# A change to a kernel

A Trainium2 kernel in raw Bass. Each change is traced through the code before it is run; then its result is given, and at the end why.

## The inputs

The reference program's inputs, by name, type and shape:

~~~text
x: float32 [8, 128, 512]
itok_B_2_6: int32 [8]
itok_B_0_2: int32 [8]
L0_cond_W_gate: float32 [1376, 512]
L0_cond_W_up: float32 [1376, 512]
L0_cond_W_down: float32 [512, 1376]
L0_cond_A_gate: float32 [1, 16, 16, 512]
L0_cond_B_gate: float32 [1, 16, 1376, 16]
L0_cond_A_up: float32 [1, 16, 16, 512]
L0_cond_B_up: float32 [1, 16, 1376, 16]
L0_cond_A_down: float32 [1, 16, 16, 1376]
L0_cond_B_down: float32 [1, 16, 512, 16]
L1_cond_W: float32 [512, 512]
L1_cond_lora_A: float32 [5, 512, 32]
L1_cond_lora_B_w: float32 [512, 32]
~~~

## The kernel

This version passes the check below. Parts that the changes do not touch are left out, as marked.

~~~python
from contextlib import ExitStack
import concourse.bass as bass
from concourse import mybir
from concourse.bass import OrderedEngineSet
F32 = mybir.dt.float32
F32R = mybir.dt.float32r
I32 = mybir.dt.int32
ALU = mybir.AluOpType
ACT = mybir.ActivationFunctionType
P = 128
SEQS = 8
TOK = SEQS * P
HALF = 512
HALVES = TOK // HALF
PER_HALF = HALF // P
H = 512
# ... lines 17 to 23 stand in the diff
PAIRS_OF_SEQS = SEQS // 2
STACK = 3 * GROUP
ADAPTERS = 16
LABELERS = 5
LORA_SCALE = 0.5
X_PIECES = HC + 1
PIECES = HC
PAIRS = (FC - 1) // 2
# ... lines 32 to 34 left out
def gated_lora_mlp_then_lora_linear(nc, x_t, sequence_indices, own, w_gate_up, w_down, w_one, a_gate_up, a_down, a_one,
                                    b_gate_up, b_down, b_one, out_t):
    with ExitStack() as ctx:
        def sb(name, shape, dt):
            return ctx.enter_context(nc.sbuf_tensor(name, shape, dt))
        def sem(name):
            return ctx.enter_context(nc.semaphore(name))
        x_hi = sb("x_hi", [P, HC, TOK], F32R)
        x_lo = sb("x_lo", [P, HC, TOK], F32R)
        x_full = sb("x_full", [P, HC, TOK], F32)
        act_hi = sb("act_hi", [P, FC, TOK], F32R)
        act_lo = sb("act_lo", [P, FC, TOK], F32R)
        w_raw = sb("w_raw", [P, 2, 2 * H], F32)
        w_hi = sb("w_hi", [P, 2, 2 * H], F32R)
        w_lo = sb("w_lo", [P, 2, 2 * H], F32R)
        b_raw = sb("b_raw", [P, 2, PAIRS_OF_SEQS * 2 * P], F32)
        b_stack = sb("b_stack", [STACK, 2, PAIRS_OF_SEQS * 2 * P], F32R)
# ... lines 52 to 70 stand in the diff
        a_one_lo = a_late[:, A1:2 * A1].rearrange("p (k c) -> p k c", k=HC)
        b_one_stack = a_late[0:STACK, 2 * A1:2 * A1 + H]
        b_down_raw = b_raw[0:STACK, :, :].rearrange("p a (b c) -> p (a b) c", c=H)
        b_down_stack = b_stack[:, :, :].rearrange("p a (b c) -> p (a b) c", c=H)
        a_one_raw = b_raw[:, 0, 0:A1]
        b_one_raw = b_raw[0:STACK, 1, 0:H]
        x_loaded = [sem(f"x_loaded{i}") for i in range(X_PIECES)]
        w0_loaded = [sem(f"w0_loaded{k}") for k in range(HC)]
        w_loaded = [sem(f"w_loaded{s}") for s in range(2)]
        down_loaded = [sem(f"down_loaded{s}") for s in range(2)]
        one_loaded = [sem(f"one_loaded{k}") for k in range(HC)]
# ... lines 82 to 87 stand in the diff
        b_loaded = sem("b_loaded")
        b_down_loaded = sem("b_down_loaded")
        b_one_loaded = sem("b_one_loaded")
# ... lines 91 to 94 left out
        t_full_ready = sem("t_full_ready")
        w_hi_ready = sem("w_hi_ready")
        w_lo_ready = sem("w_lo_ready")
        down_hi_ready = sem("down_hi_ready")
# ... lines 99 to 106 stand in the diff
        a_one_lo_ready = sem("a_one_lo_ready")
        b_hi_ready = sem("b_hi_ready")
        b_ready = sem("b_ready")
# ... lines 110 to 113 left out
        t_done = sem("t_done")
        t_hi_ready = sem("t_hi_ready")
        t_again_ready = sem("t_again_ready")
# ... lines 117 to 119 left out
        t_lo_ready = sem("t_lo_ready")
        gate_done = sem("gate_done")
        gate_up_done = sem("gate_up_done")
        silu_done = sem("silu_done")
        mult_done = sem("mult_done")
        act_hi_ready = sem("act_hi_ready")
# ... lines 126 to 132 left out
        out_ready = sem("out_ready")
        stored = sem("stored")
        block = ctx.enter_context(nc.Block())
# ... lines 136 to 145 stand in the diff
                _, values = nc.values_load_multi_w_load_instructions(
                    idx[0:1, t, :], engines=OrderedEngineSet([sp.engine]), min_val=0, max_val=n - 1,
                    skip_runtime_bounds_check_because="VectorE has brought them into the range")
                return values
            def load_gate_up(f, slot):
                sp.dma_start(w_raw[:, slot, :], w_gate_up[bass.ds(f, 1), :, :].rearrange("a p n -> (a p) n")).then_inc(w_loaded[slot], 16)
            def load_b(pair, seq, chunks=2):
                for b in range(SEQS):
                    sp.dma_start(b_raw[b % 2:STACK:2, 0:chunks, b // 2 * 2 * P:(b // 2 + 1) * 2 * P],
                                 b_gate_up[bass.ds(seq[b], 1), bass.ds(pair, 1), :, 0:chunks, :]
                                 .rearrange("i f p c n -> (i f p) c n")).then_inc(b_loaded, 16)
            def load_down(f, slot):
                sp.dma_start(w_raw[:, 1, slot * H:(slot + 1) * H],
                             w_down[bass.ds(f, 1), :, :].rearrange("a p n -> (a p) n")).then_inc(down_loaded[slot], 16)
            def load_one(k, slot, half):
                sp.dma_start(w_raw[:, slot, half * H:(half + 1) * H], w_one[k * P:(k + 1) * P, :]).then_inc(one_loaded[k], 16)
            piece = 2 * H // PIECES
            i = 0
            for k in range(HC):
                sp.dma_start(w_raw[:, 0, k * piece:(k + 1) * piece],
                             w_gate_up[0, :, k * piece:(k + 1) * piece]).then_inc(w0_loaded[k], 16)
                for tok in x_pieces[k]:
                    sp.dma_start(x_full[:, k, tok], x_t[k * P:(k + 1) * P, tok]).then_inc(x_loaded[i], 16)
# ... lines 169 to 203 stand in the diff
            for b in range(SEQS):
                sp.dma_start(b_down_raw[b % 2:STACK:2, b // 2, :],
                             b_down[bass.ds(seq[b], 1), :, :].rearrange("i p n -> (i p) n")).then_inc(b_down_loaded, 16)
            for f in (2, 3):
                sp.wait_ge(down_lo_ready, f - 1)
                load_down(f, f % 2)
            label = indices(1, LABELERS)
            sp.wait_ge(b_down_ready, 1)
            for b in range(SEQS):
                sp.dma_start(a_one_raw[:, b * P:(b + 1) * P],
                             a_one[bass.ds(label[b], 1), :, :].rearrange("i p n -> (i p) n")).then_inc(a_one_loaded, 16)
            sp.dma_start(b_one_raw, b_one).then_inc(b_one_loaded, 16)
            with sp.Fori(2, PAIRS) as pair:
                for s in range(2):
                    sp.wait_ge(down_lo_ready, 2 * pair + s - 1)
                    load_down(2 * pair + s, s)
            sp.wait_ge(down_lo_ready, FC - 2)
            load_down(FC - 1, 0)
            sp.wait_ge(down_lo_ready, FC - 1)
            load_one(2, 1, 1)
            sp.wait_ge(down_lo_ready, FC)
            load_one(3, 1, 0)
            for i, (o, tok) in enumerate(out_pieces):
                sp.wait_ge(out_ready, i + 1)
                sp.dma_start(out_t[o * P:(o + 1) * P, tok], x_full[:, o, tok]).then_inc(stored, 16)
            sp.wait_ge(stored, 16 * len(out_pieces))
        @block.gpsimd
        def _(pool):
            def b_lo(f, slot):
                pool.wait_ge(b_hi_ready, f + 1)
# ... lines 234 to 240 stand in the diff
            b_lo(FC - 1, 0)
            pool.wait_ge(b_down_hi_ready, 1)
            last = b_down_stack[2 * GROUP:STACK, :, :]
            nc.gpsimd.tensor_tensor(last, b_down_raw[2 * GROUP:STACK, :, :], last.bitcast(F32), ALU.subtract).then_inc(b_down_ready, 1)
            pool.wait_ge(b_down_ready, 1)
            pool.wait_ge(t_again_ready, 3)
            pool.wait_ge(t_lo_ready, 3)
            pool.wait_ge(mult_done, FC)
            for k in range(HC):
                nc.gpsimd.tensor_tensor(x_full[:, k, :], x_hi[:, k, :].bitcast(F32), x_lo[:, k, :].bitcast(F32),
# ... lines 251 to 253 left out
            last = b_one_stack[2 * GROUP:STACK, :]
            nc.gpsimd.tensor_tensor(last, b_one_raw[2 * GROUP:STACK, :], last.bitcast(F32), ALU.subtract).then_inc(b_one_ready, 1)
        def in_stack(part, j):
            rows = t_stack[GROUP * part:GROUP * (part + 1), :].rearrange("p (n c) -> p n c", n=HALVES)
            return rows[:, :, j * P:(j + 1) * P]
        def t_of_sequences(j):
# ... lines 260 to 269 stand in the diff
            return ap_of_columns.rearrange("p f (q h r s) -> p f q h r s", h=2, r=RANK, s=2)[:, :, :, part, :, s]
        t_banks = psum[:, bank_of(HC - 1):bank_of(HC - 1) + 2, :]
        @block.scalar
        def _(act):
            piece = 2 * H // PIECES
            def hi_of_weights(loads, f, slot):
                act.wait_ge(w_loaded[slot], loads)
                nc.scalar.copy(w_hi[:, slot, :], w_raw[:, slot, :]).then_inc(w_hi_ready, 1)
            def hi_of_b(pair, slot):
                act.wait_ge(b_loaded, 16 * SEQS * (pair + 1))
                nc.scalar.copy(b_stack[:, slot, :], b_raw[0:STACK, slot, :]).then_inc(b_hi_ready, 1)
            def hi_of_tile(hi, raw, ready):
                nc.scalar.copy(hi, raw).then_inc(ready, 1)
            def hi_of_t(use, g):
                act.wait_ge(t_full_ready, use + 1)
# ... lines 285 to 303 stand in the diff
                cols = slice(k * piece, (k + 1) * piece)
                nc.scalar.copy(w_hi[:, 0, cols], w_raw[:, 0, cols]).then_inc(w_hi_ready, 1)
                for tok in x_pieces[k]:
# ... lines 307 to 337 stand in the diff
                nc.scalar.copy(w_hi[:, 1, cols], w_raw[:, 1, cols]).then_inc(down_hi_ready, 1)
            def hi_of_one(k, slot, half):
                act.wait_ge(one_loaded[k], 16)
                cols = slice(half * H, (half + 1) * H)
                nc.scalar.copy(w_hi[:, slot, cols], w_raw[:, slot, cols]).then_inc(one_hi_ready, 1)
            act.wait_ge(gate_up_done, FC - 1)
# ... lines 344 to 351 stand in the diff
            hi_of_one(0, 0, 0)
            hi_of_one(1, 0, 1)
            hi_of_t(2, 0)
            with act.Fori(1, PAIRS) as pair:
                for s in range(2):
                    act.wait_ge(down_step_done, 2 * pair + s - 1)
                    hi_of_down(2 * pair + s, 16 * (pair + 1), s)
            act.wait_ge(down_step_done, FC - 2)
            hi_of_down(FC - 1, 16 * (PAIRS + 1), 0)
            act.wait_ge(a_one_loaded, 16 * SEQS)
            nc.scalar.copy(a_one_hi.rearrange("p k (b c) -> p k b c", b=SEQS),
                           a_one_raw.rearrange("p (b k c) -> p k b c", b=SEQS, k=HC)).then_inc(a_one_hi_ready, 1)
            act.wait_ge(b_one_loaded, 16)
            nc.scalar.copy(b_one_stack, b_one_raw).then_inc(b_one_hi_ready, 1)
            act.wait_ge(down_step_done, FC - 1)
            hi_of_one(2, 1, 1)
            for c in range(HC):
                act.wait_ge(x1_ready, c + 1)
                nc.scalar.copy(x_hi[:, c, :], x_full[:, c, :]).then_inc(x1_hi_ready, 1)
# ... lines 371 to 373 left out
        @block.vector
        def _(dve):
            piece = 2 * H // PIECES
# ... lines 377 to 387 stand in the diff
            def lo_of_last_t():
                for j in range(PER_HALF):
                    dve.wait_ge(t_one_hi_ready, j + 1)
# ... lines 391 to 407 stand in the diff
                for t, n in ((0, ADAPTERS), (1, LABELERS)):
                    last = nc.vector.tensor_scalar(idx_wrap[:, t, :], idx_raw[:, t, :], 0, n, ALU.is_lt, ALU.mult)
                last.then_inc(idx_step, 1)
# ... lines 411 to 413 left out
                for t, n in ((0, ADAPTERS), (1, LABELERS)):
# ... lines 415 to 417 left out
            for k in range(HC):
                dve.wait_ge(w_hi_ready, k + 1)
                cols = slice(k * piece, (k + 1) * piece)
                lo(w_lo[:, 0, cols], w_raw[:, 0, cols], w_hi[:, 0, cols], w_lo_ready)
                for tok in x_pieces[k]:
                    dve.wait_ge(x_hi_ready, i + 1)
                    lo(x_lo[:, k, tok], x_full[:, k, tok], x_hi[:, k, tok], x_lo_ready)
                    i += 1
# ... lines 426 to 455 stand in the diff
                lo(w_lo[:, 1, cols], w_raw[:, 1, cols], w_hi[:, 1, cols], down_lo_ready)
            def lo_of_one(k, slot, half):
                dve.wait_ge(one_hi_ready, k + 1)
                cols = slice(half * H, (half + 1) * H)
# ... lines 460 to 470 stand in the diff
            dve.wait_ge(t_down_left, 1)
            nc.vector.tensor_tensor(t_full[0], t_full[0], t_full[1], ALU.add).then_inc(t_full_ready, 1)
            lo_of_t(2, 0)
            with dve.Fori(1, PAIRS) as pair:
                lo_of_down(2 * pair, 0)
                lo_of_down(2 * pair + 1, 1)
            lo_of_down(FC - 1, 0)
            dve.wait_ge(a_one_hi_ready, 1)
            lo(a_one_lo.rearrange("p k (b c) -> p k b c", b=SEQS), a_one_raw.rearrange("p (b k c) -> p k b c", b=SEQS, k=HC),
               a_one_hi.rearrange("p k (b c) -> p k b c", b=SEQS), a_one_lo_ready)
            lo_of_one(2, 1, 1)
            def add_x(c):
                dve.wait_ge(down_done, c + 1)
                dve.wait_ge(x_full_ready, c + 1)
                at = psum[:, bank_of(c):bank_of(c) + 2, :].rearrange("p n c -> p (n c)")
                nc.vector.tensor_tensor(x_full[:, c, :], at, x_full[:, c, :], ALU.add).then_inc(x1_ready, 1)
# ... lines 487 to 496 left out
            for i, (o, tok) in enumerate(out_pieces):
                dve.wait_ge(out_done, HALVES * o + tok.start // HALF + 1)
                at = psum[:, bank_of(o) + tok.start // HALF, tok.start % HALF:(tok.stop - 1) % HALF + 1]
                nc.vector.tensor_tensor(x_full[:, o, tok], at, x_full[:, o, tok], ALU.add).then_inc(out_ready, 1)
        @block.tensor
        def _(pe):
            def product(out, w_parts, v_parts, first):
                (w_h, w_l), (v_h, v_l) = w_parts, v_parts
                for w, v in ((w_h, v_h), (w_h, v_l), (w_l, v_h)):
                    for n in range(HALVES):
                        mm = nc.tensor.matmul(out[:, n, :], w, v[:, n * HALF:(n + 1) * HALF],
                                              start=first and w is w_h and v is v_h, stop=False)
                return mm
            def t_product(out, a_h, a_l, v_h, v_l, k, first, last):
                for n in range(HALVES):
                    cols = slice(n * P, (n + 1) * P)
                    tok = slice(n * HALF, (n + 1) * HALF)
                    for w, v in ((a_h, v_h), (a_h, v_l), (a_l, v_h)):
                        mm = nc.tensor.matmul(out[:, n, :], w[:, k, cols], v[:, k, tok],
                                              start=first and w is a_h and v is v_h, stop=last and w is a_l)
                return mm
            def adapters(out, stack_of, t):
                for q in range(PAIRS_OF_SEQS):
                    n, j = divmod(q, 2)
# ... lines 521 to 543 stand in the diff
            pe.wait_ge(w_hi_ready, 1)
            for n, tok in enumerate(x_pieces[0]):
                pe.wait_ge(x_hi_ready, n + 1)
                for w, v in ((w_hi, x_hi), (w_lo, x_hi), (w_hi, x_lo)):
                    if n == 0 and w is w_lo:
# ... lines 549 to 555 stand in the diff
                pe.wait_ge(w_hi_ready, k + 1)
# ... lines 557 to 579 stand in the diff
            pe.wait_ge(a_down_lo_ready, 2)
            pe.wait_ge(act_lo_ready, FC - 1)
            for f in range(FC):
                if f == FC - 1:
                    pe.wait_ge(act_lo_ready, FC)
# ... lines 585 to 611 stand in the diff
            pe.wait_ge(down_hi_ready, FC)
            pe.wait_ge(down_lo_ready, FC)
            pe.wait_ge(t_again_ready, 3)
            pe.wait_ge(t_lo_ready, 3)
            pe.wait_ge(b_down_ready, 1)
            for c in range(HC):
                down_chunk(FC - 1, 0, c)
                adapters(banks(c), lambda q: b_down_stack[:, q, c * P:(c + 1) * P], t_stack).then_inc(down_done, 1)
            place = [(0, 0), (0, 1), (1, 1), (1, 0)]
            def one_chunk(k, o):
                slot, half = place[k]
                cols = slice(half * H + o * P, half * H + (o + 1) * P)
                product(banks(o), (w_hi[:, slot, cols], w_lo[:, slot, cols]), (x_hi[:, k, :], x_lo[:, k, :]), k == 0)
            pe.wait_ge(a_one_hi_ready, 1)
            pe.wait_ge(a_one_lo_ready, 1)
            for k in range(HC):
# ... lines 628 to 631 left out
                if k == HC - 1:
                    t_product(t_banks, a_one_hi, a_one_lo, x_hi, x_lo, k, False, True).then_inc(t_done, 1)
# ... lines 634 to 643 left out
            pe.wait_ge(t_again_ready, 4)
            for o in range(HC):
                for n in range(HALVES):
                    tok = slice(n * HALF, (n + 1) * HALF)
                    if o == HC - 1:
                        for k in range(HC):
                            slot, half = place[k]
                            cols = slice(half * H + o * P, half * H + (o + 1) * P)
                            for w, v in ((w_hi, x_hi), (w_hi, x_lo), (w_lo, x_hi)):
                                nc.tensor.matmul(banks(o)[:, n, :], w[:, slot, cols], v[:, k, tok],
                                                 start=k == 0 and w is w_hi and v is x_hi, stop=False)
                    nc.tensor.matmul(banks(o)[:, n, :], b_one_stack[:, o * P:(o + 1) * P], t_stack[:, tok],
                                     start=False, stop=True).then_inc(out_done, 1)
def kernel(x, itok_B_2_6, itok_B_0_2, L0_cond_W_gate, L0_cond_W_up, L0_cond_W_down, L0_cond_A_gate, L0_cond_B_gate,
           L0_cond_A_up, L0_cond_B_up, L0_cond_A_down, L0_cond_B_down, L1_cond_W, L1_cond_lora_A, L1_cond_lora_B_w):
# ... lines 659 to 684 stand in the diff
        "sequence_indices": np.concatenate([np.asarray(itok_B_2_6), np.asarray(itok_B_0_2)]).reshape(1, 2 * SEQS),
        "own": own, "w_gate_up": gate_up, "w_down": down, "w_one": one,
        "a_gate_up": a_gate_up, "a_down": a_down, "a_one": a_one,
        "b_gate_up": b_gate_up, "b_down": b_down, "b_one": b_one,
    }
    host = {name: np.ascontiguousarray(a) for name, a in host.items()}
    aps = [nc.dram_tensor(name, a.shape, mybir.dt.from_np(a.dtype), kind="ExternalInput").ap() for name, a in host.items()]
    out_t = nc.dram_tensor("out_t", (H, TOK), F32, kind="ExternalOutput").ap()
    gated_lora_mlp_then_lora_linear(nc, *aps, out_t)
    result = run_bass_kernel_spmd(nc, [host], core_ids=[0])
    return result.results[0]["out_t"].T.reshape(SEQS, P, H)
~~~

## The check

Each version is built for the chip and then run in the instruction-level simulator with its race detector on. The run must end, and the outputs must be finite and agree with the reference within bounds. A version can fail by a data race, a semaphore race, a deadlock, NaN or inf, wrong values, a read of memory that it has not written, or a refusal by the build. The simulator fills memory that was never written with NaN and refuses most reads of bytes that still belong to an earlier tile.

## Change 1, to the kernel above

~~~diff
--- before.py
+++ after.py
@@ -17,7 +17,7 @@
 HC = H // P
 F = 1376
 FC = -(-F // P)
-FP = FC * P
+SHORT = F - (FC - 1) * P
 RANK = 16
 GROUP = 32
 PAIR = 2 * P
@@ -52,19 +52,21 @@
         a_late = sb("a_late", [P, FC * SEQS * GROUP], F32R)
         t_stacks = [sb(f"t_stack{g}", [STACK, TOK], F32R) for g in range(2)]
         t_stack = t_stacks[0]
-        own_sb = sb("own_sb", [GROUP, HALVES, PAIR], F32)
+        own_sb = sb("own_sb", [GROUP, PAIR], F32)
         warm = sb("warm", [P, HALF], mybir.dt.bfloat16)
+        zeros = sb("zeros", [P, GROUP], mybir.dt.bfloat16)
+        silu_warm = sb("silu_warm", [1, 1], F32)
         idx_raw = sb("idx_raw", [1, 2, SEQS], I32)
         idx_wrap = sb("idx_wrap", [1, 2, SEQS], I32)
         idx_sum = sb("idx_sum", [1, 2, SEQS], I32)
         idx = sb("idx", [1, 2, SEQS], I32)
         psum = ctx.enter_context(nc.psum_tensor("psum", [P, 8, HALF], F32))
         silu = x_full[:, HC - 1, :]
+        silu_short = x_full[0:SHORT, HC - 2, :]
         a_gu_raw = x_full[:, 0, :]
         t_full = [x_full[0:GROUP, g, :] for g in range(2)]
         a_down_raw = x_full[:, 1:3, :].rearrange("p a b -> p (a b)")[:, 0:SEQS * FC * RANK]
-        a_gu_hi = act_hi[:, FC - 1, :].rearrange("p (k c) -> p k c", k=HC)
-        a_gu_lo = act_lo[:, FC - 1, :].rearrange("p (k c) -> p k c", k=HC)
+        short_hi, short_lo = [v[:, FC - HC:FC, :].rearrange("p k (g q c) -> p k g q c", g=2, q=PAIRS_OF_SEQS) for v in (act_hi, act_lo)]
         a_down_hl = a_late[:, :].rearrange("p (f c) -> p f c", f=FC)
         A1 = HC * SEQS * GROUP
         a_one_hi = a_late[:, 0:A1].rearrange("p (k c) -> p k c", k=HC)
@@ -82,6 +84,8 @@
         idx_loaded = sem("idx_loaded")
         own_loaded = sem("own_loaded")
         warm_set = sem("warm_set")
+        zeros_set = sem("zeros_set")
+        short_loaded = sem("short_loaded")
         a_gu_loaded = sem("a_gu_loaded")
         a_down_loaded = sem("a_down_loaded")
         a_one_loaded = sem("a_one_loaded")
@@ -99,8 +103,10 @@
         down_lo_ready = sem("down_lo_ready")
         one_hi_ready = sem("one_hi_ready")
         one_lo_ready = sem("one_lo_ready")
-        a_gu_hi_ready = sem("a_gu_hi_ready")
-        a_gu_lo_ready = sem("a_gu_lo_ready")
+        silu_table = sem("silu_table")
+        short_hi_ready = sem("short_hi_ready")
+        short_lo_ready = sem("short_lo_ready")
+        first_products_done = sem("first_products_done")
         a_down_hi_ready = sem("a_down_hi_ready")
         a_down_lo_ready = sem("a_down_lo_ready")
         a_one_hi_ready = sem("a_one_hi_ready")
@@ -136,10 +142,14 @@
         x_pieces = [[slice(0, HALF), slice(HALF, TOK)]] + [[slice(0, TOK)]] * (HC - 1)
         out_pieces = [(o, slice(n * HALF, (n + 1) * HALF)) for o in range(HC) for n in range(HALVES)]
         out_pieces[-1:] = [(HC - 1, slice(TOK - HALF, TOK - PAIR)), (HC - 1, slice(TOK - PAIR, TOK))]
+        def rows_of(f):
+            return SHORT if f == 1 else P
         def gate_banks(s):
             return psum[:, 4 * s:4 * s + 2, :]
         def up_banks(s):
             return psum[:, 4 * s + 2:4 * s + 4, :]
+        def first_banks(f):
+            return psum[:, 2 * f:2 * f + 2, :], psum[:, 4 + 2 * f:6 + 2 * f, :]
         @block.sync
         def _(sp):
             def indices(t, n):
@@ -169,35 +179,37 @@
                     if i == 0:
                         sp.dma_start(idx_raw[:, :, :].rearrange("p t b -> p (t b)"), sequence_indices).then_inc(idx_loaded, 16)
                     i += 1
-            sp.dma_start(own_sb[:, :, :].rearrange("p n c -> p (n c)"), own).then_inc(own_loaded, 16)
+            sp.dma_start(w_raw[:, 1, :], w_gate_up[1, :, :]).then_inc(short_loaded, 16)
             sp.wait_ge(idx_step, 3)
             seq = indices(0, ADAPTERS)
             sp.wait_ge(x_lo_ready, 2)
             for b in range(SEQS):
                 sp.dma_start(a_gu_raw[:, b * P:(b + 1) * P],
                              a_gate_up[bass.ds(seq[b], 1), :, :].rearrange("i p n -> (i p) n")).then_inc(a_gu_loaded, 16)
-            load_gate_up(1, 1)
+            sp.dma_start(own_sb[:, :], own).then_inc(own_loaded, 16)
             load_b(0, seq)
             sp.wait_ge(w_lo_ready, PIECES)
             load_gate_up(2, 0)
-            sp.wait_ge(t_again_ready, 2)
-            sp.wait_ge(t_lo_ready, 2)
-            for b in range(SEQS):
-                sp.dma_start(a_down_raw[:, b * FC * RANK:(b + 1) * FC * RANK],
-                             a_down[bass.ds(seq[b], 1), :, :].rearrange("i p n -> (i p) n")).then_inc(a_down_loaded, 16)
+            sp.wait_ge(short_lo_ready, 6)
             with sp.Fori(1, PAIRS) as pair:
                 sp.wait_ge(b_ready, 2 * pair)
                 load_b(pair, seq)
                 for s in range(2):
-                    sp.wait_ge(w_lo_ready, 2 * pair + 1 + s + PIECES - 2)
+                    sp.wait_ge(w_lo_ready, PIECES + 2 * pair + s - 2)
                     load_gate_up(2 * pair + 1 + s, 1 - s)
             sp.wait_ge(b_ready, FC - 1)
             load_b(PAIRS, seq, chunks=1)
+            sp.wait_ge(t_again_ready, 2)
+            sp.wait_ge(t_lo_ready, 2)
+            sp.wait_ge(mult_done, 2)
+            for b in range(SEQS):
+                sp.dma_start(a_down_raw[:, b * FC * RANK:(b + 1) * FC * RANK],
+                             a_down[bass.ds(seq[b], 1), :, :].rearrange("i p n -> (i p) n")).then_inc(a_down_loaded, 16)
             for f in range(2):
                 if f == 0:
-                    sp.wait_ge(w_lo_ready, PIECES + FC - 2)
+                    sp.wait_ge(w_lo_ready, PIECES + FC - 3)
                 load_down(f, f)
-            sp.wait_ge(w_lo_ready, PIECES + FC - 1)
+            sp.wait_ge(w_lo_ready, PIECES + FC - 2)
             load_one(0, 0, 0)
             load_one(1, 0, 1)
             sp.wait_ge(b_ready, FC)
@@ -234,7 +246,9 @@
                 last = b_stack[2 * GROUP:STACK, slot, :]
                 nc.gpsimd.tensor_tensor(last, b_raw[2 * GROUP:STACK, slot, :], last.bitcast(F32), ALU.subtract).then_inc(b_ready, 1)
             nc.gpsimd.memset(warm[:, :], 1.0).then_inc(warm_set, 1)
+            nc.gpsimd.memset(zeros[:, :], 0.0).then_inc(zeros_set, 1)
             pool.wait_ge(warm_set, 1)
+            pool.wait_ge(zeros_set, 1)
             with pool.Fori(0, PAIRS) as pair:
                 b_lo(2 * pair, 0)
                 b_lo(2 * pair + 1, 1)
@@ -260,10 +274,12 @@
             return t_banks[GROUP * j:GROUP * (j + 1), :, j * P:(j + 1) * P]
         def t_of_pairs(banks, q):
             return banks[GROUP * q:GROUP * (q + 1), :, q // 2 * PAIR:(q // 2 + 1) * PAIR]
-        def a_gu_columns(part, g, s):
-            return part.rearrange("p k (q g r s) -> p k q g r s", g=2, r=RANK, s=2)[:, :, :, g, :, s]
-        def a_gu_loaded_columns(g, s):
-            return a_gu_raw.rearrange("p (q s k g r) -> p k q s g r", s=2, k=HC, g=2, r=RANK)[:, :, :, s, g, :]
+        def short_parts(part, g):
+            weights = w_raw[:, 1, :].rearrange("p (k g q c) -> p k g q c", k=HC, g=2, q=1)[:, :, g, :, 0:SHORT]
+            yield part[:, :, g, :, 0:SHORT], weights.broadcast_to((P, HC, PAIRS_OF_SEQS, SHORT))
+            a = a_gu_raw.rearrange("p (q s k g r) -> p k q s g r", s=2, k=HC, g=2, r=RANK)
+            for s in range(2):
+                yield part[:, :, g, :, SHORT:P].rearrange("p k q (r s) -> p k q r s", s=2)[:, :, :, :, s], a[:, :, :, s, g, :]
         def a_down_loaded_columns(s):
             return a_down_raw.rearrange("p (q s f r) -> p f q s r", s=2, f=FC, r=RANK)[:, :, :, s, :]
         def a_down_parts(ap_of_columns, part, s):
@@ -285,19 +301,21 @@
                 nc.scalar.copy(t_stacks[g][0:GROUP, :], t_full[g]).then_inc(t_hi_ready, 1)
                 nc.scalar.copy(t_stacks[g][2 * GROUP:STACK, :], t_full[g]).then_inc(t_again_ready, 1)
             def hi_of_last_t():
-                act.wait_ge(t_done, 3)
+                act.wait_ge(t_done, 4)
                 for j in range(PER_HALF):
                     nc.scalar.activation(in_stack(0, j), t_of_sequences(j), ACT.Copy,
                                          scale=LORA_SCALE).then_inc(t_one_hi_ready, 1)
                 act.wait_ge(t_one_hi_ready, PER_HALF)
                 nc.scalar.copy(t_stack[2 * GROUP:STACK, :], t_stack[0:GROUP, :].bitcast(F32)).then_inc(t_again_ready, 1)
-            def activate(f, s):
+            def activate(f, banks):
                 act.wait_ge(gate_done, f + 1)
-                nc.scalar.activation(silu, gate_banks(s).rearrange("p n c -> p (n c)"), ACT.Silu).then_inc(silu_done, 1)
-            def hi_of_act(f, s):
+                nc.scalar.activation(silu, banks.rearrange("p n c -> p (n c)"), ACT.Silu).then_inc(silu_done, 1)
+            def hi_of_act(f, banks, rows=P):
                 act.wait_ge(mult_done, f + 1)
-                nc.scalar.copy(act_hi[:, bass.ds(f, 1), :].rearrange("p a n -> p (a n)"),
-                               up_banks(s).rearrange("p n c -> p (n c)")).then_inc(act_hi_ready, 1)
+                nc.scalar.copy(act_hi[0:rows, bass.ds(f, 1), :].rearrange("p a n -> p (a n)"),
+                               banks[0:rows].rearrange("p n c -> p (n c)")).then_inc(act_hi_ready, 1)
+            act.wait_ge(warm_set, 1)
+            nc.scalar.activation(silu_warm[:, :], warm[0:1, 0:1], ACT.Silu).then_inc(silu_table, 1)
             i = 0
             for k in range(HC):
                 act.wait_ge(w0_loaded[k], 16)
@@ -307,31 +325,44 @@
                     act.wait_ge(x_loaded[i], 16)
                     nc.scalar.copy(x_hi[:, k, tok], x_full[:, k, tok]).then_inc(x_hi_ready, 1)
                     i += 1
-            act.wait_ge(a_gu_loaded, 16 * SEQS)
             for g in range(2):
-                for s in range(2):
-                    nc.scalar.copy(a_gu_columns(a_gu_hi, g, s), a_gu_loaded_columns(g, s)).then_inc(a_gu_hi_ready, 1)
-            hi_of_weights(16, 1, 1)
+                for i, (hi, raw) in enumerate(short_parts(short_hi, g)):
+                    if g == 0 and i == 0:
+                        act.wait_ge(short_loaded, 16)
+                    if g == 0 and i == 1:
+                        act.wait_ge(a_gu_loaded, 16 * SEQS)
+                    nc.scalar.copy(hi, raw).then_inc(short_hi_ready, 1)
             hi_of_b(0, 0)
+            hi_of_b(0, 1)
+            act.wait_ge(first_products_done, 1)
+            hi_of_weights(16, 2, 0)
             hi_of_t(0, 0)
+            activate(0, first_banks(0)[0])
+            act.wait_ge(gate_done, 2)
+            nc.scalar.activation(silu_short, first_banks(1)[0][0:SHORT].rearrange("p n c -> p (n c)"), ACT.Silu).then_inc(silu_done, 1)
             hi_of_t(1, 1)
-            hi_of_b(0, 1)
-            activate(0, 0)
-            hi_of_act(0, 0)
+            hi_of_weights(16, 3, 1)
+            act.wait_ge(gate_up_done, 1)
+            hi_of_b(1, 0)
+            hi_of_act(0, first_banks(0)[1])
+            hi_of_act(1, first_banks(1)[1], SHORT)
+            def evacuate(f, s, pair_of_next):
+                act.wait_ge(mult_done, f)
+                activate(f, gate_banks(s))
+                hi_of_act(f, up_banks(s))
+                hi_of_b(pair_of_next, 1 - s)
+            def step(f, s, pair_of_next):
+                act.wait_ge(gate_up_done, f)
+                hi_of_weights(16 * pair_of_next, f + 1, 1 - s)
+                evacuate(f, s, pair_of_next)
+            evacuate(2, 0, 1)
+            with act.Fori(1, PAIRS - 1) as pair:
+                step(2 * pair + 1, 1, pair + 1)
+                step(2 * pair + 2, 0, pair + 1)
+            step(FC - 2, 1, PAIRS)
             act.wait_ge(a_down_loaded, 16 * SEQS)
             for s in range(2):
                 nc.scalar.copy(a_down_parts(a_down_hl, 0, s), a_down_loaded_columns(s)).then_inc(a_down_hi_ready, 1)
-            def step(f, s, pair_of_next):
-                act.wait_ge(gate_up_done, f)
-                hi_of_weights(16 * (pair_of_next + (1 if s == 0 else 0)), f + 1, 1 - s)
-                act.wait_ge(mult_done, f)
-                activate(f, s)
-                hi_of_act(f, s)
-                hi_of_b(pair_of_next, 1 - s)
-            with act.Fori(0, PAIRS - 1) as pair:
-                step(2 * pair + 1, 1, pair + 1)
-                step(2 * pair + 2, 0, pair + 1)
-            step(FC - 2, 1, PAIRS)
             def hi_of_down(f, loads, slot):
                 act.wait_ge(down_loaded[slot], loads)
                 cols = slice(slot * H, (slot + 1) * H)
@@ -344,8 +375,8 @@
             hi_of_down(0, 16, 0)
             hi_of_down(1, 16, 1)
             act.wait_ge(mult_done, FC - 1)
-            activate(FC - 1, 0)
-            hi_of_act(FC - 1, 0)
+            activate(FC - 1, gate_banks(0))
+            hi_of_act(FC - 1, up_banks(0))
             act.wait_ge(gate_up_done, FC)
             act.wait_ge(b_down_loaded, 16 * SEQS)
             nc.scalar.copy(b_down_stack, b_down_raw).then_inc(b_down_hi_ready, 1)
@@ -377,11 +408,14 @@
             def lo(out, raw, hi, ready):
                 nc.vector.tensor_tensor(out, raw, hi.bitcast(F32), ALU.subtract).then_inc(ready, 1)
             def lo_of_weights(f, slot):
-                dve.wait_ge(w_hi_ready, f + PIECES)
+                dve.wait_ge(w_hi_ready, PIECES + f - 1)
                 lo(w_lo[:, slot, :], w_raw[:, slot, :], w_hi[:, slot, :], w_lo_ready)
+            def own_of(pairs):
+                return own_sb[:, :].rearrange("p (n c) -> p n c", n=1).broadcast_to((GROUP, pairs, PAIR))
             def t_of_group(out, banks, q):
                 half_pairs = out.rearrange("p (n c) -> p n c", n=HALVES)[:, :, q // 2 * PAIR:(q // 2 + 1) * PAIR]
-                return nc.vector.scalar_tensor_tensor(half_pairs, t_of_pairs(banks, q), LORA_SCALE, own_sb[:, :, :], ALU.mult, ALU.mult)
+                return nc.vector.scalar_tensor_tensor(half_pairs, t_of_pairs(banks, q), LORA_SCALE, own_of(HALVES),
+                                                      ALU.mult, ALU.mult)
             def lo_of_t(use, g):
                 dve.wait_ge(t_hi_ready, use + 1)
                 lo(t_stacks[g][GROUP:2 * GROUP, :], t_full[g], t_stacks[g][0:GROUP, :], t_lo_ready)
@@ -391,17 +425,17 @@
                     nc.vector.scalar_tensor_tensor(in_stack(1, j), t_of_sequences(j), LORA_SCALE,
                                                    in_stack(0, j).bitcast(F32), ALU.mult, ALU.subtract
                                                    ).then_inc(t_one_lo_ready, 1)
-            def multiply(f, s):
+            def multiply(f, banks, silu=silu, rows=P):
                 dve.wait_ge(silu_done, f + 1)
                 dve.wait_ge(gate_up_done, f + 1)
-                up = up_banks(s).rearrange("p n c -> p (n c)")
+                up = banks[0:rows].rearrange("p n c -> p (n c)")
                 nc.vector.tensor_tensor(up, silu, up, ALU.mult).then_inc(mult_done, 1)
-            def lo_of_act(f, s):
+            def lo_of_act(f, banks, rows=P):
                 dve.wait_ge(act_hi_ready, f + 1)
                 at = bass.ds(f, 1)
-                nc.vector.tensor_tensor(act_lo[:, at, :].rearrange("p a n -> p (a n)"),
-                                        up_banks(s).rearrange("p n c -> p (n c)"),
-                                        act_hi[:, at, :].rearrange("p a n -> p (a n)").bitcast(F32),
+                nc.vector.tensor_tensor(act_lo[0:rows, at, :].rearrange("p a n -> p (a n)"),
+                                        banks[0:rows].rearrange("p n c -> p (n c)"),
+                                        act_hi[0:rows, at, :].rearrange("p a n -> p (a n)").bitcast(F32),
                                         ALU.subtract).then_inc(act_lo_ready, 1)
             def wrap_indices():
                 dve.wait_ge(idx_loaded, 16)
@@ -426,30 +460,38 @@
                 if k == 0:
                     wrap_indices()
             for g in range(2):
-                for s in range(2):
-                    dve.wait_ge(a_gu_hi_ready, 2 * g + s + 1)
-                    lo(a_gu_columns(a_gu_lo, g, s), a_gu_loaded_columns(g, s), a_gu_columns(a_gu_hi, g, s), a_gu_lo_ready)
-            lo_of_weights(1, 1)
+                for i, ((out, raw), (hi, _)) in enumerate(zip(short_parts(short_lo, g), short_parts(short_hi, g))):
+                    dve.wait_ge(short_hi_ready, 3 * g + i + 1)
+                    lo(out, raw, hi, short_lo_ready)
+            lo_of_weights(2, 0)
+            def t_of_short(g):
+                dve.wait_ge(t_done, g + 1)
+                values = first_banks(1)[g][SHORT:P].rearrange("p n (j c) -> p (n j) c", c=PAIR)
+                nc.vector.scalar_tensor_tensor(t_full[g].rearrange("p (q c) -> p q c", c=PAIR), values, LORA_SCALE,
+                                               own_of(PAIRS_OF_SEQS), ALU.mult, ALU.mult).then_inc(t_full_ready, 1)
+                lo_of_t(g, g)
             dve.wait_ge(own_loaded, 16)
-            dve.wait_ge(t_done, 1)
-            for g in range(2):
-                t_of_group(t_full[g], up_banks(1), g)
-                t_of_group(t_full[g], up_banks(1), 2 + g).then_inc(t_full_ready, 1)
-            lo_of_t(0, 0)
-            lo_of_t(1, 1)
-            multiply(0, 0)
-            lo_of_act(0, 0)
+            t_of_short(0)
+            t_of_short(1)
+            lo_of_weights(3, 1)
+            multiply(0, first_banks(0)[1])
+            multiply(1, first_banks(1)[1], silu_short, SHORT)
+            lo_of_act(0, first_banks(0)[1])
+            lo_of_act(1, first_banks(1)[1], SHORT)
+            def evacuate(f, s):
+                multiply(f, up_banks(s))
+                lo_of_act(f, up_banks(s))
+            def step(f, s):
+                lo_of_weights(f + 1, 1 - s)
+                evacuate(f, s)
+            evacuate(2, 0)
+            with dve.Fori(1, PAIRS - 1) as pair:
+                step(2 * pair + 1, 1)
+                step(2 * pair + 2, 0)
+            step(FC - 2, 1)
             for s in range(2):
                 dve.wait_ge(a_down_hi_ready, s + 1)
                 lo(a_down_parts(a_down_hl, 1, s), a_down_loaded_columns(s), a_down_parts(a_down_hl, 0, s), a_down_lo_ready)
-            def step(f, s):
-                lo_of_weights(f + 1, 1 - s)
-                multiply(f, s)
-                lo_of_act(f, s)
-            with dve.Fori(0, PAIRS - 1) as pair:
-                step(2 * pair + 1, 1)
-                step(2 * pair + 2, 0)
-            step(FC - 2, 1)
             def lo_of_down(f, slot):
                 dve.wait_ge(down_hi_ready, f + 1)
                 cols = slice(slot * H, (slot + 1) * H)
@@ -460,11 +502,10 @@
                 lo(w_lo[:, slot, cols], w_raw[:, slot, cols], w_hi[:, slot, cols], one_lo_ready)
             lo_of_down(0, 0)
             lo_of_down(1, 1)
-            multiply(FC - 1, 0)
-            lo_of_act(FC - 1, 0)
+            evacuate(FC - 1, 0)
             lo_of_one(0, 0, 0)
             lo_of_one(1, 0, 1)
-            dve.wait_ge(t_done, 2)
+            dve.wait_ge(t_done, 3)
             for q in range(2 * HALVES):
                 last = t_of_group(t_full[q % 2], t_banks, q)
             last.then_inc(t_down_left, 1)
@@ -521,23 +562,37 @@
                     mm = nc.tensor.matmul(out[:, n, j * PAIR:(j + 1) * PAIR], stack_of(q), t[:, q * PAIR:(q + 1) * PAIR],
                                           start=False, stop=j == 1)
                 return mm
-            def gate_up_chunk(k, s, which=(0, 1)):
-                for g in which:
-                    out = (gate_banks(s), up_banks(s))[g]
-                    cols = slice((2 * k + g) * P, (2 * k + g + 1) * P)
-                    product(out, (w_hi[:, s, cols], w_lo[:, s, cols]), (x_hi[:, k, :], x_lo[:, k, :]), k == 0)
-            def gate_up_adapters(f, s):
+            def gate_up_chunk(k, s, g, out):
+                cols = slice((2 * k + g) * P, (2 * k + g + 1) * P)
+                return product(out, (w_hi[:, s, cols], w_lo[:, s, cols]), (x_hi[:, k, :], x_lo[:, k, :]), k == 0)
+            def gate_up_adapters(f, s, g, out, short=False):
                 pe.wait_ge(b_ready, f + 1)
-                for g, (out, done) in enumerate(((gate_banks(s), gate_done), (up_banks(s), gate_up_done))):
-                    adapters(out, lambda q: b_stack[:, s, (2 * q + g) * P:(2 * q + g + 1) * P], t_stacks[g]).then_inc(done, 1)
+                if short:
+                    for n in range(HALVES):
+                        nc.tensor.matmul(out[SHORT:P, n, 0:GROUP], zeros[:, :], zeros[:, :], start=True, stop=False)
+                adapters(out, lambda q: b_stack[:, s, (2 * q + g) * P:(2 * q + g + 1) * P], t_stacks[g]
+                         ).then_inc((gate_done, gate_up_done)[g], 1)
+            def short_chunk(k, g):
+                for q in range(PAIRS_OF_SEQS):
+                    n, j = divmod(q, 2)
+                    tok = slice(q * PAIR, (q + 1) * PAIR)
+                    out = first_banks(1)[g][:, n, j * PAIR:(j + 1) * PAIR]
+                    for w, v in ((short_hi, x_hi), (short_hi, x_lo), (short_lo, x_hi)):
+                        mm = nc.tensor.matmul(out, w[:, k, g, q, :], v[:, k, tok],
+                                         start=k == 0 and j == 0 and w is short_hi and v is x_hi, stop=False)
+                    if k == HC - 1 and j == 1:
+                        mm = nc.tensor.matmul(out[SHORT:P, 0:GROUP], zeros[:, :], zeros[:, :], start=False, stop=True)
+                return mm
             def step(f, s):
-                pe.wait_ge(w_hi_ready, f + PIECES)
-                pe.wait_ge(w_lo_ready, f + PIECES)
+                pe.wait_ge(w_hi_ready, PIECES + f - 1)
+                pe.wait_ge(w_lo_ready, PIECES + f - 1)
                 pe.wait_ge(silu_done, f - 1)
                 pe.wait_ge(act_lo_ready, f - 1)
                 for k in range(HC):
-                    gate_up_chunk(k, s)
-                gate_up_adapters(f, s)
+                    for g, out in enumerate((gate_banks(s), up_banks(s))):
+                        gate_up_chunk(k, s, g, out)
+                for g, out in enumerate((gate_banks(s), up_banks(s))):
+                    gate_up_adapters(f, s, g, out)
             pe.wait_ge(warm_set, 1)
             for i in range(WARM_UP):
                 nc.tensor.matmul(psum[:, 7, :], warm[:, 0:P], warm[:, :], start=True, stop=True)
@@ -549,7 +604,7 @@
                         pe.wait_ge(w_lo_ready, 1)
                     if v is x_lo:
                         pe.wait_ge(x_lo_ready, n + 1)
-                    for g, out in enumerate((gate_banks(0), up_banks(0))):
+                    for g, out in enumerate(first_banks(0)):
                         nc.tensor.matmul(out[:, n, :], w[:, 0, g * P:(g + 1) * P], v[:, 0, tok],
                                          start=w is w_hi and v is x_hi, stop=False)
             for k in range(1, HC):
@@ -557,23 +612,38 @@
                 pe.wait_ge(w_lo_ready, k + 1)
                 pe.wait_ge(x_hi_ready, k + 2)
                 pe.wait_ge(x_lo_ready, k + 2)
-                gate_up_chunk(k, 0)
-            pe.wait_ge(a_gu_hi_ready, 4)
-            pe.wait_ge(a_gu_lo_ready, 4)
+                for g, out in enumerate(first_banks(0)):
+                    mm = gate_up_chunk(k, 0, g, out)
+            mm.then_inc(first_products_done, 1)
+            pe.wait_ge(zeros_set, 1)
+            for g in range(2):
+                for k in range(HC):
+                    if k == 0:
+                        pe.wait_ge(short_hi_ready, 3 * (g + 1))
+                        pe.wait_ge(short_lo_ready, 3 * (g + 1))
+                    if g == 1 and k == HC - 1:
+                        pe.wait_ge(t_again_ready, 1)
+                        pe.wait_ge(t_lo_ready, 1)
+                        for f in range(2):
+                            gate_up_adapters(f, f, 0, first_banks(f)[0], short=f == 1)
+                    mm = short_chunk(k, g)
+                mm.then_inc(t_done, 1)
+            pe.wait_ge(w_hi_ready, PIECES + 1)
+            pe.wait_ge(w_lo_ready, PIECES + 1)
+            pe.wait_ge(silu_done, 1)
             for k in range(HC):
-                mm = t_product(up_banks(1), a_gu_hi, a_gu_lo, x_hi, x_lo, k, k == 0, k == HC - 1)
-            mm.then_inc(t_done, 1)
-            pe.wait_ge(w_hi_ready, 1 + PIECES)
-            pe.wait_ge(w_lo_ready, 1 + PIECES)
-            for k in range(HC):
-                gate_up_chunk(k, 1, which=(0,))
+                gate_up_chunk(k, 0, 0, gate_banks(0))
             pe.wait_ge(t_again_ready, 2)
             pe.wait_ge(t_lo_ready, 2)
-            gate_up_adapters(0, 0)
+            for f in range(2):
+                gate_up_adapters(f, f, 1, first_banks(f)[1], short=f == 1)
+            pe.wait_ge(silu_done, 2)
             for k in range(HC):
-                gate_up_chunk(k, 1, which=(1,))
-            gate_up_adapters(1, 1)
-            with pe.Fori(1, PAIRS) as pair:
+                gate_up_chunk(k, 0, 1, up_banks(0))
+            for g, out in enumerate((gate_banks(0), up_banks(0))):
+                gate_up_adapters(2, 0, g, out)
+            step(3, 1)
+            with pe.Fori(2, PAIRS) as pair:
                 step(2 * pair, 0)
                 step(2 * pair + 1, 1)
             step(FC - 1, 0)
@@ -585,27 +655,26 @@
                 for n in range(HALVES):
                     for v in (act_hi, act_lo):
                         mm = nc.tensor.matmul(t_banks[:, n, :],
-                                              a_down_hl[:, f, n * P:(n + 1) * P],
-                                              v[:, f, n * HALF:(n + 1) * HALF],
+                                              a_down_hl[0:rows_of(f), f, n * P:(n + 1) * P],
+                                              v[0:rows_of(f), f, n * HALF:(n + 1) * HALF],
                                               start=f == 0 and v is act_hi, stop=f == FC - 1 and v is act_lo)
             mm.then_inc(t_done, 1)
             def banks(c):
                 return psum[:, bank_of(c):bank_of(c) + 2, :]
-            def down_chunk(f, slot, c, first=False):
+            def down_chunk(f, slot, c, first=False, rows=P):
                 cols = slice(slot * H + c * P, slot * H + (c + 1) * P)
-                at = bass.ds(f, 1)
-                return product(banks(c), (w_hi[:, 1, cols], w_lo[:, 1, cols]),
-                               (act_hi[:, at, :].rearrange("p a n -> p (a n)"), act_lo[:, at, :].rearrange("p a n -> p (a n)")), first)
-            def down_step(f, slot, first=False):
+                v_parts = [v[0:rows, bass.ds(f, 1), :].rearrange("p a n -> p (a n)") for v in (act_hi, act_lo)]
+                return product(banks(c), (w_hi[0:rows, 1, cols], w_lo[0:rows, 1, cols]), v_parts, first)
+            def down_step(f, slot, first=False, rows=P):
                 pe.wait_ge(down_hi_ready, f + 1)
                 pe.wait_ge(down_lo_ready, f + 1)
                 for c in range(HC):
                     if first and c == HC - 1:
                         pe.wait_ge(t_down_left, 1)
-                    mm = down_chunk(f, slot, c, first)
+                    mm = down_chunk(f, slot, c, first, rows)
                 mm.then_inc(down_step_done, 1)
             down_step(0, 0, first=True)
-            down_step(1, 1)
+            down_step(1, 1, rows=SHORT)
             with pe.Fori(1, PAIRS) as pair:
                 down_step(2 * pair, 0)
                 down_step(2 * pair + 1, 1)
@@ -659,26 +728,26 @@
     import numpy as np
     import concourse.bacc as bacc
     from concourse.bass_utils import run_bass_kernel_spmd
-    def padded(a, axis):
-        pad = [(0, 0)] * a.ndim
-        pad[axis] = (0, FP - F)
-        return np.pad(a, pad)
-    gate_up = np.stack([padded(np.asarray(w), 0).reshape(FC, P, HC, P) for w in (L0_cond_W_gate, L0_cond_W_up)])
+    def in_chunks(a, axis):
+        a = np.moveaxis(np.asarray(a), axis, 0)
+        a = np.concatenate([a[:P + SHORT], np.zeros((P - SHORT,) + a.shape[1:], a.dtype), a[P + SHORT:]])
+        return np.moveaxis(a, 0, axis)
+    gate_up = np.stack([in_chunks(w, 0).reshape(FC, P, HC, P) for w in (L0_cond_W_gate, L0_cond_W_up)])
     gate_up = gate_up.transpose(1, 4, 3, 0, 2).reshape(FC, P, 2 * H)
-    down = padded(np.asarray(L0_cond_W_down), 1).T.reshape(FC, P, H)
+    down = in_chunks(L0_cond_W_down, 1).T.reshape(FC, P, H)
     one = np.asarray(L1_cond_W).T
     a_gate_up = np.concatenate([np.asarray(L0_cond_A_gate)[0], np.asarray(L0_cond_A_up)[0]], 1)
     a_gate_up = a_gate_up.reshape(ADAPTERS, GROUP, HC, P).transpose(0, 3, 2, 1).reshape(ADAPTERS, P, HC * GROUP)
-    a_down = padded(np.asarray(L0_cond_A_down)[0], 2).reshape(ADAPTERS, RANK, FC, P).transpose(0, 3, 2, 1)
+    a_down = in_chunks(np.asarray(L0_cond_A_down)[0], 2).reshape(ADAPTERS, RANK, FC, P).transpose(0, 3, 2, 1)
     a_down = a_down.reshape(ADAPTERS, P, FC * RANK)
     a_one = np.asarray(L1_cond_lora_A).reshape(LABELERS, HC, P, GROUP).transpose(0, 2, 1, 3).reshape(LABELERS, P, HC * GROUP)
-    b_gate_up = np.stack([padded(np.asarray(b)[0], 1).reshape(ADAPTERS, FC, P, RANK) for b in (L0_cond_B_gate, L0_cond_B_up)])
+    b_gate_up = np.stack([in_chunks(np.asarray(b)[0], 1).reshape(ADAPTERS, FC, P, RANK) for b in (L0_cond_B_gate, L0_cond_B_up)])
     b_gate_up = np.tile(b_gate_up.transpose(1, 2, 4, 0, 3).reshape(ADAPTERS, FC, RANK, 2 * P), (1, 1, 3, 1))
     b_gate_up = np.pad(b_gate_up, [(0, 0), (0, FC % 2), (0, 0), (0, 0)]).reshape(ADAPTERS, -1, 2, 3 * RANK, 2 * P)
     b_gate_up = b_gate_up.transpose(0, 1, 3, 2, 4)
     b_down = np.tile(np.asarray(L0_cond_B_down)[0].transpose(0, 2, 1), (1, 3, 1))
     b_one = np.tile(np.asarray(L1_cond_lora_B_w).T, (3, 1))
-    own = np.tile(np.repeat(np.eye(2, dtype=np.float32), P, axis=1), (RANK, HALVES))
+    own = np.tile(np.repeat(np.eye(2, dtype=np.float32), P, axis=1), (RANK, 1))
     nc = bacc.Bacc("TRN2", target_bir_lowering=False, num_devices=1)
     host = {
         "x_t": np.asarray(x).reshape(TOK, H).T,
~~~

### Trace

1. Hunks, in order.
- `SHORT = 1376 - 1280 = 96` replaces `FP`. FC = 11, PAIRS = 5, PIECES = 4.
- `own_sb` shrinks to [32, 256]. New: `zeros`, `silu_warm`, `silu_short = x_full[0:96, 2, :]`, and `short_hi/lo` in act chunks 7..10.
- New semaphores: `zeros_set`, `short_loaded`, `silu_table`, `short_*_ready`, `first_products_done`.
- `first_banks(0)`: gate banks 0-1, up 4-5. `first_banks(1)`: gate 2-3, up 6-7.
- SP: chunk 1 loads on `short_loaded`, the `w_lo_ready` waits drop, the `a_down` load moves later.
- Pool: memset of `zeros`.
- `short_parts` replaces the `a_gu` views.
- ACT and DVE: new prologue, loops start at pair 1, `t_done` waits rise by one.
- PE: `short_chunk`, zero matmuls on partitions 96..127, new prologue, 96-row down products.
- Host: zero padding moves to chunk 1, `own` shrinks.

2. Weight counts. Chunk 1 no longer raises `w_hi_ready` or `w_lo_ready`, so chunk f ≥ 2 gives 4 + f − 1: 5 for f = 2, 13 for f = 10. Slot 1 loads f = 3, 5, 7, 9 give `w_loaded[1]` 16..64, slot 0 loads f = 2..10 give 16..80. ACT's `step(4, 0, 2)` waits 32 on slot 1 (f = 5), `step(3, 1, 2)` 32 on slot 0 (f = 4), `step(9, 1, 5)` 80 (f = 10). All agree.

3. SP reload waits. Pair 1, s = 0 loads f = 3 into slot 1 after `w_lo_ready` ≥ 4. The earlier readers of `w_raw[:, 1]` are covered by `short_lo_ready` ≥ 6. For s = 1, ≥ 5 means chunk 2 is split before f = 4 lands. Pair 4, s = 1: ≥ 11 is chunk 8, before f = 10. `PIECES + FC - 3` = 12 is chunk 9 in slot 1, and 13 is chunk 10. The values match the slots.

4. Can `load_b(1)` deadlock? It waits `b_ready` ≥ 2, which needs `hi_of_b(0, 0)` and `hi_of_b(0, 1)`. Both follow only the short copies on ACT. `hi_of_weights(16, 3, 1)` then needs that SP trip, which waits on nothing later in ACT's stream. No cycle forms.

5. Overwrites of `w_hi` and `b_stack`. `hi_of_weights(16, 2, 0)` follows `first_products_done`. `w_hi[:, 1]` is not read by PE before chunk 3, since the short products read `short_hi`. `hi_of_b(1, 0)` follows `gate_up_done` ≥ 1, the last f = 0 adapter read of slot 0. In `evacuate(2, 0, 1)`, `hi_of_b(1, 1)` follows `mult_done` ≥ 2, and `multiply(1)` waited on `gate_up_done` ≥ 2. `b_hi_ready` increments stay in f order: 1, 2, 3, 4.

6. `t_done`. Short g = 0 gives 1, g = 1 gives 2, the down t gives 3, the last t gives 4. The waits `g + 1`, 3 and 4 fit. PE's wait on `t_again_ready` ≥ 1 at g = 1, k = 3 needs `t_done` ≥ 1, already issued, plus ACT passing `hi_of_weights(16, 2, 0)` and DVE passing `lo_of_weights(2, 0)`. Those need only SP's `load_gate_up(2, 0)`, so they complete.

7. `t_full[g]` against `x_full`. `t_full[0]` overlays `a_gu_raw`; `t_done` ≥ 1 follows only `short_lo_ready` ≥ 3 on PE, but `lo_of_weights(2, 0)` and `t_of_short` come after all six `lo` on DVE. `t_of_short(0)` is a same-engine write after those reads, and each `lo` waited on its ACT copy. This write-after-read has one DVE instruction between and no wait on `short_lo_ready` ≥ 6 from DVE itself. Is there another path? `lo_of_weights(2, 0)` waits `w_hi_ready` ≥ 5, from ACT, which never waits on `short_lo_ready`. The DVE queue is strict FIFO per the Trainium skill, "PSUM — Partial Sum Buffer", which orders issue. Whether the detector accepts that for a write after a read is not stated. In the old code PE's wait `a_gu_lo_ready` ≥ 4 closed this; now reads 4..6 are not covered by a semaphore. The g = 1 reads 5 and 6 touch `a_gu_raw` partitions 0..31. This is a possible race.

8. `silu` and `silu_short`. `silu` overlays x chunk 3; `activate(0)` follows `gate_done` ≥ 1, behind PE's wait on `x_lo_ready` ≥ 5. `silu_short` is read by `multiply(1)`. `a_down_raw` spans 1408 columns from chunk 1, so it reaches into chunk 2. SP waits `mult_done` ≥ 2 and `t_lo_ready` ≥ 2 first, which closes it. `activate(2)` rewrites `silu` after `mult_done` ≥ 2.

9. PSUM in the short products. Gate banks 2-3: `start` on k = 0, j = 0 clears each bank, and j = 1 overwrites on clear bits. The zero matmul with `start=False` adds 0 on rows 96..127. DVE reads t from quadrant 3. PE then issues `start=True` on rows 96..127 after `t_lo_ready` ≥ 1, which follows that read. Per the Trainium skill, "PSUM — Partial Sum Buffer", this clears bits only in quadrant 3, so rows 0..95 go on accumulating. The B padding is zero and rows 96..127 are not read again. For g = 1 the waits ≥ 2 play the same part. Banks 6-7 follow the warm-up writes to bank 7 on PE, in matmul order.

10. Chunk 2 reuses banks with the new layout. Its gate goes to `gate_banks(0)` = 0-1 after `silu_done` ≥ 1, the last reader there. Its up goes to `up_banks(0)` = 2-3 after `silu_done` ≥ 2, the silu of the short gate. `step(3, 1)` writes banks 4-7 after `act_lo_ready` ≥ 2, which covers both first up tiles. `step(4, 0)` waits 3 and 3. Each reuse has its wait.

11. Concurrent bank access. ACT's silu on banks 2-3 follows `gate_done` ≥ 2, while DVE's `t_of_short(1)` reads banks 6-7. `hi_of_act(1)` follows `mult_done` ≥ 2, and `lo_of_act(1)` follows `act_hi_ready` ≥ 2. The banks are disjoint or ordered.

12. Act chunks 7..10 hold `short_*` until PE's last `short_chunk`; `hi_of_act(7)` is far downstream of `t_done` ≥ 2. Per k, g, q, columns 0..95 and 96..127 are all written by the three parts. Act chunk 1 rows 96..127 are never written, and `rows_of(1)` and `rows=SHORT` keep the down products off them. `a_down_hl` is written after loop end, with PE waiting `a_down_lo_ready` ≥ 2.

13. Operands. `t_of_short` takes PSUM from partition 96 and SBUF `own` from 0, so there is one SBUF tensor input. The zero matmul has K = 128 and M = 32 in column tile 96. The `a` views have three free dims, and the weight broadcast steps 0 in a free dim. `zeros` is read after `zeros_set`, `warm` after `warm_set`. Column order r·2+s matches `own` and the B rows `b % 2::2`. A bf16 matmul in a float32r group and the group flags are builder matters the Trainium skill does not settle.

14. Weighing. Counts, banks and values close. The one access without a semaphore is step 7: DVE's write of `t_full[0]` over `a_gu_raw` after its own reads 5 and 6, held only by FIFO order with `lo_of_weights(2, 0)` between. DVE's wait for `t_done` ≥ 1 covers only `short_lo_ready` ≥ 3. This code elsewhere guards same-engine hazards, as in `pool.wait_ge(b_down_ready, 1)`, and the removed wait `a_gu_lo_ready` ≥ 4 was the guard here. The forecast is a data race report at that write, ahead of any build question.

Verdict before the run: it fails with a data race (chance of passing: 42 in 100).

### Result

The version failed with a data race.

~~~text
RaceCondition: Single-core race (core 0)
WRITE(x_full) without proper synchronization with prior op READ(x_full) which is DVE instruction #19, but this WRITE is only synchronized with DVE instructions through #17.
Prior Instruction I-755 : DVE TensorTensor wait:S[short_hi_ready]>=5 out=[dt.float32r@act_lo_set+7776:[[11264, 128], [1024, 4], [128, 4], [2, 16]]] in=[dt.float32@x_full_set+16:[[4096, 128], [32, 4], [256, 4], [1, 16]], dt.float32@act_hi_set+7776:[[11264, 128], [1024, 4], [128, 4], [2, 16]]] op=AluOpType.subtract  update:S[short_lo_ready]++1
Current Instruction I-762 : DVE TensorScalarPtr wait:S[t_done]>=1 out=[dt.float32@x_full_set:[[4096, 32], [1, 1024]]] in=[dt.float32@psum_set+394240:[[4096, 32], [1, 1024]], 0.5, dt.float32@own_sb_set:[[256, 32], [0, 4], [1, 256]]] op0=AluOpType.mult reverse0=False op1=AluOpType.mult reverse1=False apply_transpose=False is_tensor_scalar_addr=False is_scalar_tensor_tensor=True is_tensor_tensor_scan=False negate_second_output=False  update:S[t_full_ready]++1
~~~

## Trying a fix

Step 7 found this: the prior read, waiting `short_hi_ready` >= 5, is its fifth `lo`, instruction #19; the `t_full[0]` write reaches only #17, the third. A DVE wait for `short_lo_ready` >= 6 before `t_of_short(0)` supplies the order without delaying PE's g = 0 products.

~~~diff
--- before.py
+++ after.py
@@ -472,4 +472,5 @@
                 lo_of_t(g, g)
             dve.wait_ge(own_loaded, 16)
+            dve.wait_ge(short_lo_ready, 6)
             t_of_short(0)
             t_of_short(1)
~~~

Six `lo` calls raise `short_lo_ready` once each, all ahead of the new wait in the DVE stream, so it completes, orders reads #19 and #20 before the write, and cannot deadlock. `t_full[1]` overlays x chunk 1, whose reads PE's `x_lo_ready` waits already cover. What remains is a fault the report hid, most plausibly in the zero matmuls on partitions 96 to 127 or in PSUM reuse; the counts recheck cleanly. Chance of passing: 83 in 100.

The patched version stopped with an error in the simulator.

~~~text
RuntimeError: I-1118: start=False matmul into psum accumulates into some of its elements and overwrites others (their has_written bits differ): an earlier matmul of the group wrote a different footprint
~~~

### A second try, on top of the first

The race is gone, and a fault it hid now shows. The message gives I-1118 without its lines; the one printed `start=False` matmul that meets mixed bits is the first of `adapters` for f = 1, g = 0. There `gate_up_adapters(..., short=True)` first issues `start=True` into `out[SHORT:P, n, 0:GROUP]`. That clears quadrant 3 of the whole bank and sets bits in columns 0..31 only. The q = 0 adapter covers 128 partitions and 256 columns: it accumulates on rows 0..95 but overwrites columns 32..255 of rows 96..127. Step 9 checked rows 0..95 and missed this. The reopening matmul must set all 512 columns: `zeros` stationary against `warm` moving is 32 by 512 and still yields zero. Both g calls use this line. The zero matmul in `short_chunk` meets only set bits.

~~~diff
--- before.py
+++ after.py
@@ -571,5 +571,5 @@
                 if short:
                     for n in range(HALVES):
-                        nc.tensor.matmul(out[SHORT:P, n, 0:GROUP], zeros[:, :], zeros[:, :], start=True, stop=False)
+                        nc.tensor.matmul(out[SHORT:P, n, :], zeros[:, :], warm[:, :], start=True, stop=False)
                 adapters(out, lambda q: b_stack[:, s, (2 * q + g) * P:(2 * q + g + 1) * P], t_stacks[g]
                          ).then_inc((gate_done, gate_up_done)[g], 1)
~~~

With every column of quadrant 3 set, both adapters of a bank accumulate on all 128 partitions. PE already waited for `warm_set` and `zeros_set`, and `warm` is finite, so the product is zero. The wider write follows `t_again_ready` and `t_lo_ready`, after DVE has read t. No count or space changes. The remaining risk is another hidden fault further on, in the rebuilt loops or the 96-row down products. Chance of passing: 85 in 100.

The patched version passed the check.

The patched version passed the whole check; it was not run on a chip. The new wait cures the race and gives up only DVE's start of `t_of_short(0)` before its sixth `lo` completes. "the one printed `start=False` matmul" is false: the adapters of q = 1, 2 and 3, and all four at g = 1, would meet mixed bits too. "must set all 512 columns" is too strong: limiting the short adapters to rows 0..95 and dropping the reopening matmul was another way, not run.

## Why change 1 failed

By the first message, a write after a read on DVE needs a wait or an explicit drain; queue order does not count. In the passing kernel, `pe.wait_ge(a_gu_lo_ready, 4)` before the first `t_done` covered every such read.

Harm on a chip is not settled. The Trainium skill, "VectorE: DVE Perf Modes", measures a read after a write, which one intervening DVE op removes. `lo_of_weights(2, 0)` stands between here, but a write after a read is a different pair.

The second rule comes from the second message: in the simulator, a `start=False` matmul issued as these are must find all the bits of its output alike. Before the change no zero matmul reopened one quadrant of a bank whose other quadrants stayed set.

On a chip, the Trainium skill's "PSUM — Partial Sum Buffer" has each element add or overwrite by its own bit, without an error. Rows 0..95 would still accumulate, and rows 96..127 are not read again before a fresh start. So the 32-column form is refused by the simulator, with no wrong value on a chip shown.

The trace in hindsight. Step 7 decided the first result, and that finding holds.

Step 6 is false in "Those need only SP's `load_gate_up(2, 0)`". ACT also waits on `first_products_done` ≥ 1 and, earlier in `hi_of_b(0, 0)`, on `b_loaded` ≥ 128. Its finding of no deadlock stands.

Step 9 is right about rows 0..95 but did not ask what the adapters meet in quadrant 3, so step 14's "Counts, banks and values close" was too early. Step 13 left the group flags to the builder: the build accepted them, and the simulator refused the mixed footprint. The patched version's pass covers the values of steps 9 and 12 with the 512-column zero matmul, not with the 32-column form. Step 14's choice of race over pass was a guess about the detector.

To carry over. When a change splits one wait on a full count into per-group waits, list each buffer that is overwritten behind the first group's signal. Check that the writer's semaphore chain reaches the last read of those bytes, including reads on the writer's own engine. When a matmul restarts part of a bank, check that each later accumulating matmul finds one bit state over its whole output.
